# A change to a kernel

A Trainium2 kernel in raw Bass. Each change is traced through the code before it is run; then its result is given, and at the end why.

## The inputs

The reference program's inputs, by name, type and shape:

~~~text
x: float32 [96, 1024]
src: int32 [1632]
dst: int32 [1632]
edge_type_5: int32 [1632]
L0_gnn_edge_type_weights: float32 [4]
L0_gnn_wq: float32 [1024, 1024]
L0_gnn_bq: float32 [1024]
L0_gnn_wk: float32 [1024, 1024]
L0_gnn_bk: float32 [1024]
L0_gnn_wv: float32 [1024, 1024]
L0_gnn_bv: float32 [1024]
L0_gnn_wiq: float32 [1024, 1024]
L0_gnn_biq: float32 [1024]
L0_gnn_wik: float32 [1024, 1024]
L0_gnn_bik: float32 [1024]
L0_gnn_wiv: float32 [1024, 1024]
L0_gnn_biv: float32 [1024]
L0_gnn_wo: float32 [1024, 1024]
L0_gnn_bo: float32 [1024]
L1_gnn_W_self0: float32 [1024, 1024]
L1_gnn_W_neigh0: float32 [1024, 1024]
L1_gnn_b0: float32 [1024]
L1_gnn_W_self1: float32 [1024, 1024]
L1_gnn_W_neigh1: float32 [1024, 1024]
L1_gnn_b1: float32 [1024]
L2_gnn_W: float32 [1024, 1024]
L2_gnn_b: float32 [1024]
L3_gnn_W1: float32 [1024, 256]
L3_gnn_b1: float32 [256]
L3_gnn_W2: float32 [256, 1024]
L3_gnn_b2: float32 [1024]
~~~

## The kernel

This version passes the check below. Parts that the changes do not touch are left out, as marked.

~~~python
import concourse.bass as bass
from concourse import mybir
from contextlib import ExitStack
N, D, F = 96, 1024, 256
P = 128
KC = D // P
H, DH = 16, 64
NE, EC = 1632, 17
HB = D // 2
HC = KC // 2
TW = HC * N
SR, BR = 44, 76
LN_EPS = 1e-5
SCALE = 1.0 / DH ** 0.5
NO_EDGE = -1.0e30
TRI = 32768.0
UNITS, UNIT = 50, 2 * D
RAW, RING = 5, 10
DIRECT_UNITS = (20, 21, 22)
Q, K, V, Q2, K2, V2, O, SAGE0, SAGE1, GCN2, GCN3A, GCN3B = range(12)
FIRST_UNIT = {Q: 0, K: 4, V: 8, Q2: 12, K2: 16, V2: 20, O: 24, SAGE0: 28, SAGE1: 36, GCN2: 44, GCN3A: 48, GCN3B: 49}
SPLIT = [g for g in range(2 * UNITS) if g // 2 not in DIRECT_UNITS]
PLACE = {g: s for s, g in enumerate(SPLIT)}
BY_DVE = 1
BEFORE = {i: sum(g < 2 * u for g in SPLIT) for i, u in FIRST_UNIT.items()}
EVENTS = [("h0T", 2), ("eqA", 2), ("eqB", 2), ("qT", 2), ("voids", 1), ("kT", 2), ("keyA", 2), ("keyB", 2),
          ("counts", 1), ("vT", 2), ("degrees", 1), ("q2T", 2), ("k2T", 2), ("scores0", 2), ("scores1", 2), ("probsT0", 2), ("probsT1", 2),
          ("headsT", 2), ("h1T", 2), ("mean1T", 2), ("rowsum", 1), ("hiddenT", 2), ("mean2T", 2), ("h2T", 2),
          ("h3T", 2), ("gT", 1)]
def bank_fills():
    count, out = [0] * 8, {}
    for t, (name, halves) in enumerate(EVENTS):
        for j in range(halves):
            b = 4 + 2 * (t % 2) + j
            count[b] += 1
            out[name, j] = (b, count[b])
    return out
FILL = bank_fills()
for _i in range(12):
    for _j in range(2):
        FILL[_i, _j] = (2 * (_i % 2) + _j, _i // 2 + 1)
WARM = {"h0T": 18, "h1T": 14, "hiddenT": 2, "h2T": 14, "h3T": 14}
PIECES = [(0, 5), (5, 9), (9, 13), (13, 17)]
ACT_HI = ["h0T", "qT", "kT", "vT", "headsT", "h1T", "mean1T", "hiddenT", "mean2T", "h2T", "h3T", "gT"]
HI_COUNT = {}
for _name in ACT_HI:
    for _j in range(1 if _name == "gT" else 2):
        HI_COUNT[_name, _j] = len(HI_COUNT) + 1
def gnn_kernel(nc, x_in, weights, biases, edges, edge_w, out):
    f32, f32r, bf16, i32 = mybir.dt.float32, mybir.dt.float32r, mybir.dt.bfloat16, mybir.dt.int32
    ALU, ACT, AX = mybir.AluOpType, mybir.ActivationFunctionType, mybir.AxisListType
    ctx = ExitStack()
    with ctx:
        def sb(name, shape, dt=f32):
            return ctx.enter_context(nc.sbuf_tensor(name, shape, dt))
        def sem(name):
            return ctx.enter_context(nc.semaphore(name))
        raw = sb("raw", [P, RAW, 2, D])
        w_hi = sb("w_hi", [P, RING, D], f32r)
        w_lo = sb("w_lo", [P, RING, D], f32r)
        x = sb("x", [N, D])
        h = sb("h", [N, D])
        ev = sb("ev", [N, 2, D])
        a_hi = sb("a_hi", [P, 3, KC, N], f32r)
        a_lo = sb("a_lo", [P, 3, KC, N], f32r)
        vT = sb("vT", [P, KC, N])
        q2T = sb("q2T", [P, KC, N])
        k2T = sb("k2T", [P, KC, N])
        S = sb("S", [N, EC, N])
        PT = sb("PT", [N, EC, N])
# ... lines 71 to 75 left out
        b_parts = sb("b_parts", [BR, D], f32r)
        b_raw = ev[0:BR, 1, :]
# ... lines 78 to 81 left out
        ident = sb("ident", [N, N])
# ... lines 83 to 94 left out
        key = sb("key", [N, EC])
# ... lines 96 to 103 left out
        C = sb("C", [N, 2, N])
# ... lines 105 to 107 left out
        A1T = sb("A1T", [N, N])
        A2T = sb("A2T", [N, N])
        A3T = sb("A3T", [N, N])
        atmp = sb("atmp", [N, 4, N])
        stats = sb("stats", [N, 2, 6])
        mv = sb("mv", [N, 2])
        lnc = sb("lnc", [N, 3])
        nmax = sb("nmax", [N, 2, H])
        rsum = sb("rsum", [N, 2, H])
        psum = [ctx.enter_context(nc.psum_tensor(f"bank{b}", [P, HB], f32)) for b in range(8)]
        x_loaded = [sem(f"x_loaded{j}") for j in range(2)]
        edges_loaded, biases_loaded, ew_loaded = sem("edges_loaded"), sem("biases_loaded"), sem("ew_loaded")
        raw_loaded = [sem(f"raw_loaded{r}") for r in range(RAW)]
        raw_used = [sem(f"raw_used{r}") for r in range(RAW)]
        hi_ready = sem("hi_ready")
        first_hi = sem("first_hi")
        ring_free = sem("ring_free")
        full = [sem(f"full{b}") for b in range(8)]
        drained = [sem(f"drained{b}") for b in range(8)]
        act_hi = sem("act_hi")
        normed = sem("normed")
        var_ready, std_ready, coef_ready = sem("var_ready"), sem("std_ready"), sem("coef_ready")
        cleared, bias_hi, bias_lo = sem("cleared"), sem("bias_hi"), sem("bias_lo")
        warm_ready, sel_f_ready, sel_ready, ident_ready = sem("warm_ready"), sem("sel_f_ready"), sem("sel_ready"), sem("ident_ready")
        diag_ready, tri_ready, live_ready = sem("diag_ready"), sem("tri_ready"), sem("live_ready")
# ... lines 133 to 135 left out
        A1_ready, A23_ready = sem("A1_ready"), sem("A23_ready")
# ... lines 137 to 139 left out
        def tcols(j):
            return slice(j * HC, (j + 1) * HC)
        def hcols(j):
            return slice(j * HB, (j + 1) * HB)
        def tview(b, rows=P, k=HC):
            return psum[b][0:rows, 0:k * N].rearrange("p (c n) -> p c n", n=N)
        block = ctx.enter_context(nc.Block())
        @block.sync
        def _(sp):
            for j in range(2):
                sp.dma_start(x[:, hcols(j)], x_in[:, hcols(j)]).then_inc(x_loaded[j], 16)
            def load(u, r):
                sp.dma_start(raw[:, r, :, :].rearrange("p c n -> p (c n)"), weights[u]).then_inc(raw_loaded[r], 16)
            for r in range(RAW):
                load(r, r)
            with sp.Fori(1, UNITS // RAW) as turn:
                for r in range(RAW):
                    sp.wait_ge(raw_used[r], turn * 2)
                    load(turn * RAW + r, r)
            for j in range(2):
                sp.wait_ge(out_ready, j + 1)
                sp.dma_start(out[:, hcols(j)], x[:, hcols(j)]).then_inc(stored, 16)
            sp.wait_ge(stored, 32)
# ... lines 163 to 165 left out
            def step(ins):
                steps[0] += 1
                ins.then_inc(pool_step, 1)
                pool.wait_ge(pool_step, steps[0])
# ... lines 170 to 243 left out
        def _(act):
            a = nc.scalar
            steps, done = [0], [BY_DVE]
            def step(ins):
                steps[0] += 1
                ins.then_inc(act_step, 1)
                act.wait_ge(act_step, steps[0])
            def weights_hi(upto):
                while done[0] < min(upto, len(SPLIT)):
                    s = done[0]
                    u, c = divmod(SPLIT[s], 2)
                    if c == 0 or s == BY_DVE:
                        act.wait_ge(raw_loaded[u % RAW], 16 * (u // RAW + 1))
                    if s >= RING:
                        act.wait_ge(ring_free, s - RING + 1)
                    a.activation(w_hi[:, s % RING, :], raw[:, u % RAW, c, :], ACT.Copy).then_inc(hi_ready, 1)
                    done[0] += 1
            def wait_full(key):
                b, n = FILL[key]
                act.wait_ge(full[b], n)
                return b
            def copy_out(i, halves=(0, 1), func=ACT.Copy, cols=HB):
                for j in halves:
                    b = wait_full((i, j))
                    a.activation(ev[:, i % 2, j * HB:j * HB + cols], psum[b][0:N, 0:cols], func)\
                        .then_inc(drained[b], 1)
            def acts_hi(name, slot, halves=2, k=HC):
                for j in range(halves):
                    b = wait_full((name, j))
                    a.activation(a_hi[:, slot, j * HC:j * HC + k, :], tview(b, k=k), ACT.Copy).then_inc(act_hi, 1)
            def transposed_out(name, j, tile):
                b = wait_full((name, j))
                a.activation(tile[:, tcols(j), :], tview(b), ACT.Copy).then_inc(drained[b], 1)
            def norm(layer):
                act.wait_ge(var_ready, layer + 1)
                a.activation(lnc[:, 0:1], mv[:, 1:2], ACT.Sqrt).then_inc(std_ready, 1)
                act.wait_ge(coef_ready, layer + 1)
                for j in range(2):
                    a.activation(h[:, hcols(j)], x[:, hcols(j)], ACT.Relu, bias=lnc[:, 2:3], scale=lnc[:, 1:2])\
                        .then_inc(normed, 1)
            act.dma_start(edges_i[:, :, :], edges).then_inc(edges_loaded, 16)
            act.dma_start(ew[:, :], edge_w.to_broadcast([N, 4])).then_inc(ew_loaded, 16)
            act.wait_ge(cleared, 1)
            for p in (0, 32, 64):
                act.dma_start(b_raw[p:p + 12, :], biases).then_inc(biases_loaded, 16)
            act.wait_ge(biases_loaded, 48)
            a.activation(b_parts[:, :], b_raw, ACT.Copy).then_inc(bias_hi, 1)
            act.wait_ge(sel_f_ready, 1)
            a.activation(sel[:, :, :], sel_f, ACT.Copy).then_inc(sel_ready, 1)
            norm(0)
            acts_hi("h0T", 0)
            weights_hi(BEFORE[K] + 2)
            copy_out(Q)
            weights_hi(BEFORE[V])
# ... lines 298 to 306 left out
            step(a.activation(ews[:, 1, :], ews[:, 0, :], ACT.Exp, scale=-1.0))
            step(a.activation(ews[:, 2, :], ews[:, 1, :], ACT.Ln, bias=1.0))
            weights_hi(BEFORE[K2])
            b = wait_full(("vT", 0))
            a.activation(vT[:, 0:4, :], tview(b), ACT.Copy).then_inc(drained[b], 1)
            b = wait_full(("vT", 1))
            step(a.activation(vT[:, 4:6, :], tview(b)[:, 0:2, :], ACT.Copy))
            a.activation(a_hi[:, 0, 6:8, :], tview(b)[:, 2:4, :], ACT.Copy).then_inc(act_hi, 2)
            weights_hi(BEFORE[K2] + 2)
            copy_out(Q2)
            weights_hi(BEFORE[V2])
            transposed_out("q2T", 0, q2T)
            transposed_out("q2T", 1, q2T)
            weights_hi(BEFORE[V2] + 1)
            copy_out(K2)
            transposed_out("k2T", 0, k2T)
            weights_hi(BEFORE[V2] + 2)
            for p in range(4):
                act.wait_ge(max_ready, p + 1)
                for hh in range(4 * p, 4 * p + 4):
                    a.activation(S[:, hh, :], S[:, hh, :], ACT.Exp, bias=nmax[:, 1, hh:hh + 1],
                                 accum_out=rsum[:, 0, hh:hh + 1]).then_inc(exp_ready, 1)
                weights_hi(BEFORE[O] + p)
            copy_out(V2, (0,))
            for p in (0, 2):
                b = wait_full((f"probsT{p // 2}", p % 2))
                a.activation(PT[:, 4 * p:4 * p + 4, :], tview(b, N), ACT.Copy).then_inc(drained[b], 1)
            acts_hi("headsT", 1)
            weights_hi(BEFORE[SAGE0] + 3)
# ... lines 336 to 351 left out
            weights_hi(BEFORE[GCN3A] + 3)
            norm(3)
            acts_hi("h3T", 1)
            weights_hi(len(SPLIT))
            copy_out(GCN3A, (0,), ACT.Relu, F)
            acts_hi("gT", 2, 1, 2)
        @block.vector
        def _(dve):
            v = nc.vector
            steps, done = [0], [0]
            def step(ins):
                steps[0] += 1
                ins.then_inc(dve_step, 1)
                dve.wait_ge(dve_step, steps[0])
            def weights_lo(upto):
                while done[0] < min(upto, len(SPLIT)):
                    s = done[0]
                    u, c = divmod(SPLIT[s], 2)
                    if s < BY_DVE:
                        dve.wait_ge(first_hi, s + 1)
                    else:
                        dve.wait_ge(hi_ready, s - BY_DVE + 1)
                    v.tensor_tensor(w_lo[:, s % RING, :], raw[:, u % RAW, c, :], w_hi[:, s % RING, :].bitcast(f32),
                                    ALU.subtract).then_inc(raw_used[u % RAW], 1)
                    done[0] += 1
            def wait_full(key):
                b, n = FILL[key]
                dve.wait_ge(full[b], n)
                return b
            def copy_out(i, j):
                b = wait_full((i, j))
                v.tensor_copy(ev[:, i % 2, hcols(j)], psum[b][0:N, :]).then_inc(drained[b], 1)
            def acts_lo(name, slot, halves=2, k=HC):
                for j in range(halves):
                    b, _ = FILL[name, j]
                    dve.wait_ge(act_hi, HI_COUNT[name, j])
                    v.tensor_tensor(a_lo[:, slot, j * HC:j * HC + k, :], tview(b, k=k),
                                    a_hi[:, slot, j * HC:j * HC + k, :].bitcast(f32), ALU.subtract)\
                        .then_inc(drained[b], 1)
            def transposed_out(name, j, tile):
                b = wait_full((name, j))
                v.tensor_copy(tile[:, tcols(j), :], tview(b)).then_inc(drained[b], 1)
            def residual(i):
                for j in range(2):
                    b = wait_full((i, j))
                    v.tensor_tensor(x[:, hcols(j)], psum[b][0:N, :], x[:, hcols(j)], ALU.add).then_inc(drained[b], 1)
                    dve.wait_ge(drained[b], FILL[i, j][1])
                    ins = v.bn_stats(stats[:, j, :], x[:, hcols(j)])
                    if j == 1:
                        step(ins)
                    else:
                        ins.then_inc(dve_step, 1)
                        steps[0] += 1
            def norm(layer):
                step(v.bn_aggr(mv[:, :], stats[:, :, :].rearrange("p a b -> p (a b)")))
                v.tensor_scalar(mv[:, 1:2], mv[:, 1:2], LN_EPS, None, ALU.add).then_inc(var_ready, 1)
                dve.wait_ge(std_ready, layer + 1)
                step(v.reciprocal(lnc[:, 1:2], lnc[:, 0:1]))
                v.scalar_tensor_tensor(lnc[:, 2:3], mv[:, 0:1], -1.0, lnc[:, 1:2], ALU.mult, ALU.mult)\
                    .then_inc(coef_ready, 1)
            v.memset(warm[:, :], 0.0).then_inc(warm_ready, 1)
            v.memset(b_raw, 0.0).then_inc(cleared, 1)
            v.memset(rs[:, :].bitcast(f32), 0.0).then_inc(cleared, 1)
            for j in range(2):
                dve.wait_ge(x_loaded[j], 16)
                step(v.bn_stats(stats[:, j, :], x[:, hcols(j)]))
            norm(0)
            dve.wait_ge(raw_loaded[0], 16)
            for s in range(BY_DVE):
                v.tensor_copy(w_hi[:, s, :], raw[:, 0, s, :]).then_inc(first_hi, 1)
            weights_lo(BY_DVE)
            acts_lo("h0T", 0)
            weights_lo(BEFORE[K] + 4)
            def mark_same(name, p):
                c0, c1 = PIECES[p]
                b = wait_full((name, p % 2))
                v.tensor_tensor(same[:, c0:c1, :], tview(b, N, c1 - c0),
                                pair[:, c0:c1].unsqueeze(2).to_broadcast([N, c1 - c0, N]), ALU.is_equal)\
                    .then_inc(drained[b], 1)
# ... lines 431 to 445 left out
            def last_keys(name, p):
                c0, c1 = PIECES[p]
                b = wait_full((name, p % 2))
                v.tensor_reduce(out=kmax[:, p, :], in_=tview(b, N, c1 - c0).rearrange("p c d -> p d c"), axis=AX.X,
                                op=ALU.max).then_inc(drained[b], 1)
# ... lines 451 to 467 left out
            b = wait_full(("counts", 0))
            v.tensor_copy(C[:, :, :], tview(b, N, 2)).then_inc(drained[b], 1)
            weights_lo(BEFORE[K2])
            b, _ = FILL["vT", 1]
            dve.wait_ge(act_hi, HI_COUNT["vT", 1])
            v.tensor_tensor(a_lo[:, 0, 6:8, :], tview(b)[:, 2:4, :], a_hi[:, 0, 6:8, :].bitcast(f32), ALU.subtract)\
                .then_inc(drained[b], 1)
            weights_lo(BEFORE[K2] + 4)
            b = wait_full(("degrees", 0))
            step(v.tensor_scalar(mdeg[:, 0, :], psum[b][0:N, 0:N], 1.0, None, ALU.max))
            v.reciprocal(mdeg[:, 1, :], mdeg[:, 0, :]).then_inc(mdeg_ready, 1)
            v.tensor_scalar(deg[:, :], psum[b][0:N, 0:2 * N + 2], 1.0, None, ALU.add).then_inc(drained[b], 1)
            weights_lo(BEFORE[V2] + 1)
            transposed_out("k2T", 1, k2T)
            weights_lo(BEFORE[V2] + 2)
            dve.wait_ge(mask_ready, 1)
            for p in range(4):
                name = f"scores{p // 2}"
                b = wait_full((name, p % 2))
                heads = slice(4 * p, 4 * p + 4)
                v.scalar_tensor_tensor(S[:, heads, :], tview(b, N), SCALE,
                                       mask[:, :].unsqueeze(1).to_broadcast([N, 4, N]), ALU.mult, ALU.add)\
                    .then_inc(drained[b], 1)
                dve.wait_ge(drained[b], FILL[name, p % 2][1])
                step(v.reduce_max(nmax[:, 0, heads], S[:, heads, :], AX.X))
                v.tensor_scalar(nmax[:, 1, heads], nmax[:, 0, heads], -1.0, None, ALU.mult).then_inc(max_ready, 1)
            for p in range(4):
                weights_lo(BEFORE[O] + p)
                heads = slice(4 * p, 4 * p + 4)
                dve.wait_ge(exp_ready, 4 * p + 4)
                step(v.reciprocal(rsum[:, 1, heads], rsum[:, 0, heads]))
                v.tensor_tensor(S[:, heads, :], S[:, heads, :],
# ... lines 500 to 506 left out
            acts_lo("headsT", 1)
            weights_lo(BEFORE[SAGE0] + 2)
            residual(O)
            norm(1)
            weights_lo(BEFORE[SAGE0] + 4)
            acts_lo("h1T", 2)
            acts_lo("mean1T", 0)
# ... lines 514 to 526 left out
            acts_lo("mean2T", 2)
            weights_lo(BEFORE[GCN2] + 2)
            residual(SAGE1)
            norm(2)
            weights_lo(BEFORE[GCN2] + 4)
            acts_lo("h2T", 0)
            weights_lo(BEFORE[GCN3A] + 2)
            residual(GCN2)
            norm(3)
            weights_lo(BEFORE[GCN3A] + 3)
            acts_lo("h3T", 1)
            weights_lo(len(SPLIT))
            acts_lo("gT", 2, 1, 2)
            for j in range(2):
                b = wait_full((GCN3B, j))
                v.tensor_tensor(x[:, hcols(j)], psum[b][0:N, :], x[:, hcols(j)], ALU.add).then_inc(out_ready, 1)
        @block.tensor
        def _(pe):
            t = nc.tensor
            owed = [False]
            def refill(key):
                b, n = FILL[key]
                if n > 1:
                    pe.wait_ge(drained[b], n - 1)
                return b
            def wait_drained(key):
                b, n = FILL[key]
                pe.wait_ge(drained[b], n)
            def bias(i):
                halves, cols = (1, F) if i == GCN3A else (2, HB)
                for j in range(halves):
                    b = refill((i, j))
                    if i == GCN2:
                        if j == 0:
                            wait_drained(("rowsum", 0))
                        lhs, rows = rs[:, :], BR
                    else:
                        lhs, rows = sel[:, i, :], SR
                    ins = t.matmul(psum[b][0:N, 0:cols], lhs, b_parts[0:rows, j * HB:j * HB + cols], start=True,
                                   stop=False)
                    if owed[0]:
                        ins.then_inc(ring_free, 1)
                        owed[0] = False
            def keep_warm(name, count):
                b = refill((name, 0))
                for _ in range(count):
                    t.matmul(psum[b][0:N, :], warm[:, 0:N], warm[:, :], start=True, stop=True)
            def product(i, slot, ready, first=0, last=True, begin=0, end=KC):
                for k in range(begin, end):
                    if k % HC == 0:
                        wait_drained((ready, k // HC))
                    g = 2 * (FIRST_UNIT[i] + first) + k
                    u = g // 2
                    final = last and k == KC - 1
                    if u in DIRECT_UNITS:
                        pe.wait_ge(raw_loaded[u % RAW], 16 * (u // RAW + 1))
                        for j in range(2):
                            ins = t.matmul(psum[FILL[i, j][0]][0:N, :], vT[:, k, :], raw[:, u % RAW, g % 2, hcols(j)],
                                           start=False, stop=False)
                        ins.then_inc(raw_used[u % RAW], 1)
                        continue
                    s = PLACE[g]
                    r = s % RING
                    wait_split(g)
                    hi, lo = a_hi[:, slot, k, :], a_lo[:, slot, k, :]
                    order = ([(j, n) for j in range(2) for n in range(3)] if final else
                             [(0, 0), (1, 0), (0, 1), (1, 1), (0, 2), (1, 2)])
                    for j, n in order:
                        lhs, rhs = ((hi, w_hi), (hi, w_lo), (lo, w_hi))[n]
                        b = FILL[i, j][0]
                        ins = t.matmul(psum[b][0:N, :], lhs, rhs[:, r, hcols(j)], start=False, stop=final and n == 2)
                        if final and n == 2:
                            ins.then_inc(full[b], 1)
                    if final:
                        owed[0] = True
                    else:
                        ins.then_inc(ring_free, 1)
            def wait_split(g):
                u, c = divmod(g, 2)
                pe.wait_ge(raw_used[u % RAW], 2 * (u // RAW) + c + 1)
            def transpose(name, tile, j):
                b = refill((name, j))
                for c in range(HC):
                    k = j * HC + c
                    ins = t.transpose(psum[b][:, c * N:(c + 1) * N], tile[:, k * P:(k + 1) * P], ident[:, :])
                ins.then_inc(full[b], 1)
            def aggregate(name, tile, AT, halves=2, k=HC):
                for j in range(halves):
                    b = refill((name, j))
                    for c in range(k):
                        kk = j * HC + c
                        ins = t.matmul(psum[b][:, c * N:(c + 1) * N], tile[:, kk * P:(kk + 1) * P], AT[:, :],
                                       start=True, stop=True)
                    ins.then_inc(full[b], 1)
            def transpose_result(name, i):
                for j in range(2):
                    wait_drained((i, j))
                    transpose(name, ev[:, i % 2, :], j)
            def compare_pairs(name, p):
                c0, c1 = PIECES[p]
                b = refill((name, p % 2))
                o = psum[b][0:N, 0:(c1 - c0) * N]
                t.matmul(o, ones[:, :], diag[:, c0:c1, :].rearrange("p c n -> p (c n)"), start=True, stop=False)
                t.matmul(o.rearrange("p (c n) -> p c n", n=N), ident_b[:, :],
                         tri_b[:, :].unsqueeze(1).to_broadcast([N, c1 - c0, N]), start=False, stop=True)\
                    .then_inc(full[b], 1)
            def pair_keys(name, p):
                c0, c1 = PIECES[p]
                b = refill((name, p % 2))
                for c in range(c0, c1):
                    ins = t.matmul(psum[b][0:N, (c - c0) * N:(c - c0 + 1) * N], oh_src[:, c, :], oh_key[:, c, :],
                                   start=True, stop=True)
                ins.then_inc(full[b], 1)
            pe.wait_ge(warm_ready, 1)
            keep_warm("h0T", WARM["h0T"])
            pe.wait_ge(sel_ready, 1)
            pe.wait_ge(bias_lo, 1)
            bias(Q)
            pe.wait_ge(ident_ready, 1)
            for j in range(2):
                pe.wait_ge(normed, j + 1)
                transpose("h0T", h, j)
            product(Q, 0, "h0T")
            bias(K)
            product(K, 0, "h0T", end=2, last=False)
            pe.wait_ge(diag_ready, 1)
            pe.wait_ge(tri_ready, 1)
            for p in (0, 1):
# ... lines 655 to 659 left out
            transpose_result("qT", Q)
            product(K, 0, "h0T", begin=6)
            bias(V)
            product(V, 0, "h0T", end=1, last=False)
            for p, name in enumerate(("eqA", "eqA", "eqB", "eqB")):
                wait_drained((name, p % 2))
            b = refill(("voids", 0))
            for c in range(EC):
                ins = t.matmul(psum[b][0:N, c:c + 1], same[:, c, :], ones_b[:, :], start=True, stop=True)
            ins.then_inc(full[b], 1)
            product(V, 0, "h0T", begin=1, end=6, last=False)
            transpose_result("kT", K)
            product(V, 0, "h0T", begin=6)
            bias(Q2)
# ... lines 674 to 700 left out
            transpose_result("q2T", Q2)
            product(K2, 2, "kT", begin=6)
            bias(V2)
            product(V2, 0, "vT", end=1, last=False)
            transpose_result("k2T", K2)
            product(V2, 0, "vT", begin=1, end=2, last=False)
            for e in range(2):
                wait_drained(("q2T", e))
                wait_drained(("k2T", e))
                for j in range(2):
                    b = refill((f"scores{e}", j))
                    for c in range(HC):
                        rows, kk = slice(DH * j, DH * j + DH), HC * e + c
                        ins = t.matmul(psum[b][0:N, c * N:(c + 1) * N], q2T[rows, kk, :], k2T[rows, kk, :],
                                       start=True, stop=True)
                    ins.then_inc(full[b], 1)
            product(V2, 0, "vT", begin=2)
            bias(O)
            for p in range(4):
                name = f"probsT{p // 2}"
# ... lines 721 to 737 left out
            product(O, 1, "headsT")
            bias(SAGE0)
            keep_warm("h1T", WARM["h1T"])
            for j in range(2):
                pe.wait_ge(normed, 2 + j + 1)
                transpose("h1T", h, j)
            pe.wait_ge(A1_ready, 1)
            aggregate("mean1T", h, A1T)
            product(SAGE0, 2, "h1T", last=False, end=4)
            pe.wait_ge(A23_ready, 1)
            b = refill(("rowsum", 0))
            t.matmul(psum[b][0:12, 0:N], bcol[:, :], A2T[:, :], start=True, stop=True).then_inc(full[b], 1)
            product(SAGE0, 2, "h1T", last=False, begin=4)
            product(SAGE0, 0, "mean1T", first=4)
            bias(SAGE1)
            keep_warm("hiddenT", WARM["hiddenT"])
            transpose_result("hiddenT", SAGE0)
            aggregate("mean2T", ev[:, SAGE0 % 2, :], A1T)
            product(SAGE1, 1, "hiddenT", last=False)
            product(SAGE1, 2, "mean2T", first=4)
            bias(GCN2)
            keep_warm("h2T", WARM["h2T"])
            pe.wait_ge(normed, 6)
            aggregate("h2T", h, A2T)
            product(GCN2, 0, "h2T")
            bias(GCN3A)
            keep_warm("h3T", WARM["h3T"])
            pe.wait_ge(A23_ready, 2)
            pe.wait_ge(normed, 8)
            aggregate("h3T", h, A3T)
            b = FILL[GCN3A, 0][0]
            for k in range(KC):
                g = 2 * FIRST_UNIT[GCN3A] + k // 4
                if k % 4 == 0:
                    wait_drained(("h3T", k // HC))
                    wait_split(g)
                r, c = PLACE[g] % RING, slice((k % 4) * F, (k % 4 + 1) * F)
                for n, (lhs, rhs) in enumerate(((a_hi, w_hi), (a_hi, w_lo), (a_lo, w_hi))):
                    ins = t.matmul(psum[b][0:N, 0:F], lhs[:, 1, k, :], rhs[:, r, c], start=False,
                                   stop=(k == KC - 1 and n == 2))
            ins.then_inc(full[b], 1)
            bias(GCN3B)
            wait_drained((GCN3A, 0))
            aggregate("gT", ev[:, GCN3A % 2, :], A3T, 1, 2)
            wait_drained(("gT", 0))
            for k in range(2):
                wait_split(2 * FIRST_UNIT[GCN3B] + k)
            for j in range(2):
                b = FILL[GCN3B, j][0]
                for k in range(2):
                    r = PLACE[2 * FIRST_UNIT[GCN3B] + k] % RING
                    for n, (lhs, rhs) in enumerate(((a_hi, w_hi), (a_hi, w_lo), (a_lo, w_hi))):
                        ins = t.matmul(psum[b][0:N, :], lhs[:, 2, k, :], rhs[:, r, hcols(j)], start=False,
                                       stop=(k == 1 and n == 2))
                ins.then_inc(full[b], 1)
WEIGHTS = [("L0_gnn_wq", True), ("L0_gnn_wk", True), ("L0_gnn_wv", True), ("L0_gnn_wiq", True), ("L0_gnn_wik", True),
# ... lines 794 to 796 left out
BIASES = ["L0_gnn_bq", "L0_gnn_bk", "L0_gnn_bv", "L0_gnn_biq", "L0_gnn_bik", "L0_gnn_biv", "L0_gnn_bo", "L1_gnn_b0",
          "L1_gnn_b1", "L2_gnn_b", "L3_gnn_b1", "L3_gnn_b2"]
def kernel(**inputs):
# ... lines 800 to 806 left out
        rows, cols = w.shape
# ... lines 808 to 810 left out
    biases = np.zeros((12, D), np.float32)
# ... lines 812 to 820 left out
    args = [nc.dram_tensor(f"in_{k}", a.shape, mybir.dt.from_np(a.dtype), kind="ExternalInput").ap()
            for k, a in arrays.items()]
    args.append(nc.dram_tensor("out_x", (N, D), mybir.dt.float32, kind="ExternalOutput").ap())
# ... lines 824 to 827 left out
~~~

## The check

Each version is built for the chip and then run in the instruction-level simulator with its race detector on. The run must end, and the outputs must be finite and agree with the reference within bounds. A version can fail by a data race, a semaphore race, a deadlock, NaN or inf, wrong values, a read of memory that it has not written, or a refusal by the build. The simulator fills memory that was never written with NaN and refuses most reads of bytes that still belong to an earlier tile.

## Change 1, to the kernel above

~~~diff
--- before.py
+++ after.py
@@ -16,13 +16,11 @@
 TRI = 32768.0
 UNITS, UNIT = 50, 2 * D
 RAW, RING = 5, 10
-DIRECT_UNITS = (20, 21, 22)
 Q, K, V, Q2, K2, V2, O, SAGE0, SAGE1, GCN2, GCN3A, GCN3B = range(12)
 FIRST_UNIT = {Q: 0, K: 4, V: 8, Q2: 12, K2: 16, V2: 20, O: 24, SAGE0: 28, SAGE1: 36, GCN2: 44, GCN3A: 48, GCN3B: 49}
-SPLIT = [g for g in range(2 * UNITS) if g // 2 not in DIRECT_UNITS]
-PLACE = {g: s for s, g in enumerate(SPLIT)}
+CHUNKS = 2 * UNITS
 BY_DVE = 1
-BEFORE = {i: sum(g < 2 * u for g in SPLIT) for i, u in FIRST_UNIT.items()}
+BEFORE = {i: 2 * u for i, u in FIRST_UNIT.items()}
 EVENTS = [("h0T", 2), ("eqA", 2), ("eqB", 2), ("qT", 2), ("voids", 1), ("kT", 2), ("keyA", 2), ("keyB", 2),
           ("counts", 1), ("vT", 2), ("degrees", 1), ("q2T", 2), ("k2T", 2), ("scores0", 2), ("scores1", 2), ("probsT0", 2), ("probsT1", 2),
           ("headsT", 2), ("h1T", 2), ("mean1T", 2), ("rowsum", 1), ("hiddenT", 2), ("mean2T", 2), ("h2T", 2),
@@ -63,7 +61,6 @@
         ev = sb("ev", [N, 2, D])
         a_hi = sb("a_hi", [P, 3, KC, N], f32r)
         a_lo = sb("a_lo", [P, 3, KC, N], f32r)
-        vT = sb("vT", [P, KC, N])
         q2T = sb("q2T", [P, KC, N])
         k2T = sb("k2T", [P, KC, N])
         S = sb("S", [N, EC, N])
@@ -111,7 +108,9 @@
         atmp = sb("atmp", [N, 4, N])
         stats = sb("stats", [N, 2, 6])
         mv = sb("mv", [N, 2])
-        lnc = sb("lnc", [N, 3])
+        std = sb("std", [N, 2])
+        eps = sb("eps", [N, 1])
+        scaled_m = sb("scaled_m", [N, 2, N])
         nmax = sb("nmax", [N, 2, H])
         rsum = sb("rsum", [N, 2, H])
         psum = [ctx.enter_context(nc.psum_tensor(f"bank{b}", [P, HB], f32)) for b in range(8)]
@@ -125,8 +124,9 @@
         full = [sem(f"full{b}") for b in range(8)]
         drained = [sem(f"drained{b}") for b in range(8)]
         act_hi = sem("act_hi")
-        normed = sem("normed")
-        var_ready, std_ready, coef_ready = sem("var_ready"), sem("std_ready"), sem("coef_ready")
+        centered = sem("centered")
+        scaled = sem("scaled")
+        var_ready, std_ready = sem("var_ready"), sem("std_ready")
         cleared, bias_hi, bias_lo = sem("cleared"), sem("bias_hi"), sem("bias_lo")
         warm_ready, sel_f_ready, sel_ready, ident_ready = sem("warm_ready"), sem("sel_f_ready"), sem("sel_ready"), sem("ident_ready")
         diag_ready, tri_ready, live_ready = sem("diag_ready"), sem("tri_ready"), sem("live_ready")
@@ -148,6 +148,9 @@
         def _(sp):
             for j in range(2):
                 sp.dma_start(x[:, hcols(j)], x_in[:, hcols(j)]).then_inc(x_loaded[j], 16)
+            sp.wait_ge(cleared, 1)
+            for p in (0, 32, 64):
+                sp.dma_start(b_raw[p:p + 12, :], biases).then_inc(biases_loaded, 16)
             def load(u, r):
                 sp.dma_start(raw[:, r, :, :].rearrange("p c n -> p (c n)"), weights[u]).then_inc(raw_loaded[r], 16)
             for r in range(RAW):
@@ -249,9 +252,9 @@
                 ins.then_inc(act_step, 1)
                 act.wait_ge(act_step, steps[0])
             def weights_hi(upto):
-                while done[0] < min(upto, len(SPLIT)):
+                while done[0] < min(upto, CHUNKS):
                     s = done[0]
-                    u, c = divmod(SPLIT[s], 2)
+                    u, c = divmod(s, 2)
                     if c == 0 or s == BY_DVE:
                         act.wait_ge(raw_loaded[u % RAW], 16 * (u // RAW + 1))
                     if s >= RING:
@@ -276,22 +279,17 @@
                 a.activation(tile[:, tcols(j), :], tview(b), ACT.Copy).then_inc(drained[b], 1)
             def norm(layer):
                 act.wait_ge(var_ready, layer + 1)
-                a.activation(lnc[:, 0:1], mv[:, 1:2], ACT.Sqrt).then_inc(std_ready, 1)
-                act.wait_ge(coef_ready, layer + 1)
-                for j in range(2):
-                    a.activation(h[:, hcols(j)], x[:, hcols(j)], ACT.Relu, bias=lnc[:, 2:3], scale=lnc[:, 1:2])\
-                        .then_inc(normed, 1)
+                a.activation(std[:, 0:1], mv[:, 1:2], ACT.Sqrt, bias=eps[:, :]).then_inc(std_ready, 1)
             act.dma_start(edges_i[:, :, :], edges).then_inc(edges_loaded, 16)
             act.dma_start(ew[:, :], edge_w.to_broadcast([N, 4])).then_inc(ew_loaded, 16)
-            act.wait_ge(cleared, 1)
-            for p in (0, 32, 64):
-                act.dma_start(b_raw[p:p + 12, :], biases).then_inc(biases_loaded, 16)
+            act.wait_ge(cleared, 3)
+            norm(0)
+            acts_hi("h0T", 0)
+            weights_hi(3)
             act.wait_ge(biases_loaded, 48)
             a.activation(b_parts[:, :], b_raw, ACT.Copy).then_inc(bias_hi, 1)
             act.wait_ge(sel_f_ready, 1)
             a.activation(sel[:, :, :], sel_f, ACT.Copy).then_inc(sel_ready, 1)
-            norm(0)
-            acts_hi("h0T", 0)
             weights_hi(BEFORE[K] + 2)
             copy_out(Q)
             weights_hi(BEFORE[V])
@@ -307,26 +305,23 @@
             step(a.activation(ews[:, 1, :], ews[:, 0, :], ACT.Exp, scale=-1.0))
             step(a.activation(ews[:, 2, :], ews[:, 1, :], ACT.Ln, bias=1.0))
             weights_hi(BEFORE[K2])
-            b = wait_full(("vT", 0))
-            a.activation(vT[:, 0:4, :], tview(b), ACT.Copy).then_inc(drained[b], 1)
-            b = wait_full(("vT", 1))
-            step(a.activation(vT[:, 4:6, :], tview(b)[:, 0:2, :], ACT.Copy))
-            a.activation(a_hi[:, 0, 6:8, :], tview(b)[:, 2:4, :], ACT.Copy).then_inc(act_hi, 2)
+            acts_hi("vT", 0)
             weights_hi(BEFORE[K2] + 2)
             copy_out(Q2)
             weights_hi(BEFORE[V2])
             transposed_out("q2T", 0, q2T)
             transposed_out("q2T", 1, q2T)
-            weights_hi(BEFORE[V2] + 1)
+            weights_hi(BEFORE[V2] + 2)
             copy_out(K2)
+            weights_hi(BEFORE[V2] + 3)
             transposed_out("k2T", 0, k2T)
-            weights_hi(BEFORE[V2] + 2)
+            weights_hi(BEFORE[V2] + 5)
             for p in range(4):
                 act.wait_ge(max_ready, p + 1)
                 for hh in range(4 * p, 4 * p + 4):
                     a.activation(S[:, hh, :], S[:, hh, :], ACT.Exp, bias=nmax[:, 1, hh:hh + 1],
                                  accum_out=rsum[:, 0, hh:hh + 1]).then_inc(exp_ready, 1)
-                weights_hi(BEFORE[O] + p)
+                weights_hi(BEFORE[V2] + 6 + 2 * p)
             copy_out(V2, (0,))
             for p in (0, 2):
                 b = wait_full((f"probsT{p // 2}", p % 2))
@@ -352,7 +347,7 @@
             weights_hi(BEFORE[GCN3A] + 3)
             norm(3)
             acts_hi("h3T", 1)
-            weights_hi(len(SPLIT))
+            weights_hi(CHUNKS)
             copy_out(GCN3A, (0,), ACT.Relu, F)
             acts_hi("gT", 2, 1, 2)
         @block.vector
@@ -364,9 +359,9 @@
                 ins.then_inc(dve_step, 1)
                 dve.wait_ge(dve_step, steps[0])
             def weights_lo(upto):
-                while done[0] < min(upto, len(SPLIT)):
+                while done[0] < min(upto, CHUNKS):
                     s = done[0]
-                    u, c = divmod(SPLIT[s], 2)
+                    u, c = divmod(s, 2)
                     if s < BY_DVE:
                         dve.wait_ge(first_hi, s + 1)
                     else:
@@ -402,20 +397,27 @@
                     else:
                         ins.then_inc(dve_step, 1)
                         steps[0] += 1
-            def norm(layer):
-                step(v.bn_aggr(mv[:, :], stats[:, :, :].rearrange("p a b -> p (a b)")))
-                v.tensor_scalar(mv[:, 1:2], mv[:, 1:2], LN_EPS, None, ALU.add).then_inc(var_ready, 1)
+            def norm(layer, matrices):
+                v.bn_aggr(mv[:, :], stats[:, :, :].rearrange("p a b -> p (a b)")).then_inc(var_ready, 1)
+                dve.wait_ge(var_ready, layer + 1)
+                v.tensor_scalar(h[:, hcols(0)], x[:, hcols(0)], mv[:, 0:1], 0.0, ALU.subtract, ALU.max)\
+                    .then_inc(centered, 1)
                 dve.wait_ge(std_ready, layer + 1)
-                step(v.reciprocal(lnc[:, 1:2], lnc[:, 0:1]))
-                v.scalar_tensor_tensor(lnc[:, 2:3], mv[:, 0:1], -1.0, lnc[:, 1:2], ALU.mult, ALU.mult)\
-                    .then_inc(coef_ready, 1)
+                step(v.reciprocal(std[:, 1:2], std[:, 0:1]))
+                for n, M in enumerate(matrices):
+                    v.tensor_scalar(scaled_m[:, n, :], M[:, :], std[:, 1:2], None, ALU.mult).then_inc(scaled, 1)
+                    if n == 0:
+                        v.tensor_scalar(h[:, hcols(1)], x[:, hcols(1)], mv[:, 0:1], 0.0, ALU.subtract, ALU.max)\
+                            .then_inc(centered, 1)
+            v.memset(b_raw, 0.0).then_inc(cleared, 1)
             v.memset(warm[:, :], 0.0).then_inc(warm_ready, 1)
-            v.memset(b_raw, 0.0).then_inc(cleared, 1)
             v.memset(rs[:, :].bitcast(f32), 0.0).then_inc(cleared, 1)
+            v.memset(eps[:, :], LN_EPS).then_inc(cleared, 1)
             for j in range(2):
                 dve.wait_ge(x_loaded[j], 16)
                 step(v.bn_stats(stats[:, j, :], x[:, hcols(j)]))
-            norm(0)
+            dve.wait_ge(ident_ready, 1)
+            norm(0, (ident,))
             dve.wait_ge(raw_loaded[0], 16)
             for s in range(BY_DVE):
                 v.tensor_copy(w_hi[:, s, :], raw[:, 0, s, :]).then_inc(first_hi, 1)
@@ -468,18 +470,15 @@
             b = wait_full(("counts", 0))
             v.tensor_copy(C[:, :, :], tview(b, N, 2)).then_inc(drained[b], 1)
             weights_lo(BEFORE[K2])
-            b, _ = FILL["vT", 1]
-            dve.wait_ge(act_hi, HI_COUNT["vT", 1])
-            v.tensor_tensor(a_lo[:, 0, 6:8, :], tview(b)[:, 2:4, :], a_hi[:, 0, 6:8, :].bitcast(f32), ALU.subtract)\
-                .then_inc(drained[b], 1)
+            acts_lo("vT", 0)
             weights_lo(BEFORE[K2] + 4)
             b = wait_full(("degrees", 0))
             step(v.tensor_scalar(mdeg[:, 0, :], psum[b][0:N, 0:N], 1.0, None, ALU.max))
             v.reciprocal(mdeg[:, 1, :], mdeg[:, 0, :]).then_inc(mdeg_ready, 1)
             v.tensor_scalar(deg[:, :], psum[b][0:N, 0:2 * N + 2], 1.0, None, ALU.add).then_inc(drained[b], 1)
-            weights_lo(BEFORE[V2] + 1)
+            weights_lo(BEFORE[V2] + 3)
             transposed_out("k2T", 1, k2T)
-            weights_lo(BEFORE[V2] + 2)
+            weights_lo(BEFORE[V2] + 4)
             dve.wait_ge(mask_ready, 1)
             for p in range(4):
                 name = f"scores{p // 2}"
@@ -492,7 +491,7 @@
                 step(v.reduce_max(nmax[:, 0, heads], S[:, heads, :], AX.X))
                 v.tensor_scalar(nmax[:, 1, heads], nmax[:, 0, heads], -1.0, None, ALU.mult).then_inc(max_ready, 1)
             for p in range(4):
-                weights_lo(BEFORE[O] + p)
+                weights_lo(BEFORE[V2] + 5 + 2 * p)
                 heads = slice(4 * p, 4 * p + 4)
                 dve.wait_ge(exp_ready, 4 * p + 4)
                 step(v.reciprocal(rsum[:, 1, heads], rsum[:, 0, heads]))
@@ -507,7 +506,8 @@
             acts_lo("headsT", 1)
             weights_lo(BEFORE[SAGE0] + 2)
             residual(O)
-            norm(1)
+            dve.wait_ge(A1_ready, 1)
+            norm(1, (ident, A1T))
             weights_lo(BEFORE[SAGE0] + 4)
             acts_lo("h1T", 2)
             acts_lo("mean1T", 0)
@@ -527,15 +527,16 @@
             acts_lo("mean2T", 2)
             weights_lo(BEFORE[GCN2] + 2)
             residual(SAGE1)
-            norm(2)
+            dve.wait_ge(A23_ready, 2)
+            norm(2, (A2T,))
             weights_lo(BEFORE[GCN2] + 4)
             acts_lo("h2T", 0)
             weights_lo(BEFORE[GCN3A] + 2)
             residual(GCN2)
-            norm(3)
+            norm(3, (A3T,))
             weights_lo(BEFORE[GCN3A] + 3)
             acts_lo("h3T", 1)
-            weights_lo(len(SPLIT))
+            weights_lo(CHUNKS)
             acts_lo("gT", 2, 1, 2)
             for j in range(2):
                 b = wait_full((GCN3B, j))
@@ -552,7 +553,7 @@
             def wait_drained(key):
                 b, n = FILL[key]
                 pe.wait_ge(drained[b], n)
-            def bias(i):
+            def bias(i, opens=True):
                 halves, cols = (1, F) if i == GCN3A else (2, HB)
                 for j in range(halves):
                     b = refill((i, j))
@@ -562,7 +563,7 @@
                         lhs, rows = rs[:, :], BR
                     else:
                         lhs, rows = sel[:, i, :], SR
-                    ins = t.matmul(psum[b][0:N, 0:cols], lhs, b_parts[0:rows, j * HB:j * HB + cols], start=True,
+                    ins = t.matmul(psum[b][0:N, 0:cols], lhs, b_parts[0:rows, j * HB:j * HB + cols], start=opens,
                                    stop=False)
                     if owed[0]:
                         ins.then_inc(ring_free, 1)
@@ -571,36 +572,51 @@
                 b = refill((name, 0))
                 for _ in range(count):
                     t.matmul(psum[b][0:N, :], warm[:, 0:N], warm[:, :], start=True, stop=True)
-            def product(i, slot, ready, first=0, last=True, begin=0, end=KC):
-                for k in range(begin, end):
-                    if k % HC == 0:
+            def wait_high(key):
+                pe.wait_ge(act_hi, HI_COUNT[key])
+            def product(i, slot, ready, first=0, last=True, begin=0, end=KC, opens=False):
+                g0 = 2 * (FIRST_UNIT[i] + first)
+                banks = [FILL[i, j][0] for j in range(2)]
+                def term(k, n, j, start=False, stop=False):
+                    lhs, rhs = ((a_hi, w_hi), (a_hi, w_lo), (a_lo, w_hi))[n]
+                    return t.matmul(psum[banks[j]][0:N, :], lhs[:, slot, k, :], rhs[:, (g0 + k) % RING, hcols(j)],
+                                    start=start, stop=stop)
+                k = begin
+                while k < end:
+                    if k % HC == 0 and k > 0:
                         wait_drained((ready, k // HC))
-                    g = 2 * (FIRST_UNIT[i] + first) + k
-                    u = g // 2
-                    final = last and k == KC - 1
-                    if u in DIRECT_UNITS:
-                        pe.wait_ge(raw_loaded[u % RAW], 16 * (u // RAW + 1))
+                    if k == 0:
+                        wait_high((ready, 0))
+                        for kk in (0, 1):
+                            wait_split(g0 + kk)
+                            for n in (0, 1):
+                                for j in range(2):
+                                    term(kk, n, j, start=opens and kk == n == 0)
+                        wait_drained((ready, 0))
+                        for kk in (0, 1):
+                            for j in range(2):
+                                ins = term(kk, 2, j)
+                            ins.then_inc(ring_free, 1)
+                        k += 2
+                    elif last and k == KC - 2:
+                        for kk in (k, k + 1):
+                            wait_split(g0 + kk)
                         for j in range(2):
-                            ins = t.matmul(psum[FILL[i, j][0]][0:N, :], vT[:, k, :], raw[:, u % RAW, g % 2, hcols(j)],
-                                           start=False, stop=False)
-                        ins.then_inc(raw_used[u % RAW], 1)
-                        continue
-                    s = PLACE[g]
-                    r = s % RING
-                    wait_split(g)
-                    hi, lo = a_hi[:, slot, k, :], a_lo[:, slot, k, :]
-                    order = ([(j, n) for j in range(2) for n in range(3)] if final else
-                             [(0, 0), (1, 0), (0, 1), (1, 1), (0, 2), (1, 2)])
-                    for j, n in order:
-                        lhs, rhs = ((hi, w_hi), (hi, w_lo), (lo, w_hi))[n]
-                        b = FILL[i, j][0]
-                        ins = t.matmul(psum[b][0:N, :], lhs, rhs[:, r, hcols(j)], start=False, stop=final and n == 2)
-                        if final and n == 2:
-                            ins.then_inc(full[b], 1)
-                    if final:
+                            for kk in (k, k + 1):
+                                for n in range(3):
+                                    ins = term(kk, n, j, stop=(kk == KC - 1 and n == 2))
+                                if kk == k and j == 1:
+                                    ins.then_inc(ring_free, 1)
+                            ins.then_inc(full[banks[j]], 1)
                         owed[0] = True
+                        k += 2
                     else:
+                        wait_split(g0 + k)
+                        for n in range(3):
+                            for j in range(2):
+                                ins = term(k, n, j)
                         ins.then_inc(ring_free, 1)
+                        k += 1
             def wait_split(g):
                 u, c = divmod(g, 2)
                 pe.wait_ge(raw_used[u % RAW], 2 * (u // RAW) + c + 1)
@@ -610,13 +626,15 @@
                     k = j * HC + c
                     ins = t.transpose(psum[b][:, c * N:(c + 1) * N], tile[:, k * P:(k + 1) * P], ident[:, :])
                 ins.then_inc(full[b], 1)
-            def aggregate(name, tile, AT, halves=2, k=HC):
+            def aggregate(name, tile, AT, halves=2, k=HC, layer=None):
                 for j in range(halves):
+                    if layer is not None:
+                        pe.wait_ge(centered, 2 * layer + j + 1)
                     b = refill((name, j))
                     for c in range(k):
                         kk = j * HC + c
-                        ins = t.matmul(psum[b][:, c * N:(c + 1) * N], tile[:, kk * P:(kk + 1) * P], AT[:, :],
-                                       start=True, stop=True)
+                        ins = t.matmul(psum[b][:, c * N:(c + 1) * N], tile[:, kk * P:(kk + 1) * P], AT, start=True,
+                                       stop=True)
                     ins.then_inc(full[b], 1)
             def transpose_result(name, i):
                 for j in range(2):
@@ -639,14 +657,14 @@
                 ins.then_inc(full[b], 1)
             pe.wait_ge(warm_ready, 1)
             keep_warm("h0T", WARM["h0T"])
+            pe.wait_ge(scaled, 1)
+            aggregate("h0T", h, scaled_m[:, 0, :], layer=0)
+            product(Q, 0, "h0T", end=6, last=False, opens=True)
             pe.wait_ge(sel_ready, 1)
             pe.wait_ge(bias_lo, 1)
-            bias(Q)
+            bias(Q, opens=False)
+            product(Q, 0, "h0T", begin=6)
             pe.wait_ge(ident_ready, 1)
-            for j in range(2):
-                pe.wait_ge(normed, j + 1)
-                transpose("h0T", h, j)
-            product(Q, 0, "h0T")
             bias(K)
             product(K, 0, "h0T", end=2, last=False)
             pe.wait_ge(diag_ready, 1)
@@ -660,14 +678,14 @@
             transpose_result("qT", Q)
             product(K, 0, "h0T", begin=6)
             bias(V)
-            product(V, 0, "h0T", end=1, last=False)
+            product(V, 0, "h0T", end=2, last=False)
             for p, name in enumerate(("eqA", "eqA", "eqB", "eqB")):
                 wait_drained((name, p % 2))
             b = refill(("voids", 0))
             for c in range(EC):
                 ins = t.matmul(psum[b][0:N, c:c + 1], same[:, c, :], ones_b[:, :], start=True, stop=True)
             ins.then_inc(full[b], 1)
-            product(V, 0, "h0T", begin=1, end=6, last=False)
+            product(V, 0, "h0T", begin=2, end=6, last=False)
             transpose_result("kT", K)
             product(V, 0, "h0T", begin=6)
             bias(Q2)
@@ -701,9 +719,9 @@
             transpose_result("q2T", Q2)
             product(K2, 2, "kT", begin=6)
             bias(V2)
-            product(V2, 0, "vT", end=1, last=False)
+            product(V2, 0, "vT", end=2, last=False)
             transpose_result("k2T", K2)
-            product(V2, 0, "vT", begin=1, end=2, last=False)
+            product(V2, 0, "vT", begin=2, end=3, last=False)
             for e in range(2):
                 wait_drained(("q2T", e))
                 wait_drained(("k2T", e))
@@ -714,7 +732,7 @@
                         ins = t.matmul(psum[b][0:N, c * N:(c + 1) * N], q2T[rows, kk, :], k2T[rows, kk, :],
                                        start=True, stop=True)
                     ins.then_inc(full[b], 1)
-            product(V2, 0, "vT", begin=2)
+            product(V2, 0, "vT", begin=3)
             bias(O)
             for p in range(4):
                 name = f"probsT{p // 2}"
@@ -738,11 +756,10 @@
             product(O, 1, "headsT")
             bias(SAGE0)
             keep_warm("h1T", WARM["h1T"])
-            for j in range(2):
-                pe.wait_ge(normed, 2 + j + 1)
-                transpose("h1T", h, j)
-            pe.wait_ge(A1_ready, 1)
-            aggregate("mean1T", h, A1T)
+            pe.wait_ge(scaled, 2)
+            aggregate("h1T", h, scaled_m[:, 0, :], layer=1)
+            pe.wait_ge(scaled, 3)
+            aggregate("mean1T", h, scaled_m[:, 1, :])
             product(SAGE0, 2, "h1T", last=False, end=4)
             pe.wait_ge(A23_ready, 1)
             b = refill(("rowsum", 0))
@@ -752,40 +769,39 @@
             bias(SAGE1)
             keep_warm("hiddenT", WARM["hiddenT"])
             transpose_result("hiddenT", SAGE0)
-            aggregate("mean2T", ev[:, SAGE0 % 2, :], A1T)
+            aggregate("mean2T", ev[:, SAGE0 % 2, :], A1T[:, :])
             product(SAGE1, 1, "hiddenT", last=False)
             product(SAGE1, 2, "mean2T", first=4)
             bias(GCN2)
             keep_warm("h2T", WARM["h2T"])
-            pe.wait_ge(normed, 6)
-            aggregate("h2T", h, A2T)
+            pe.wait_ge(scaled, 4)
+            aggregate("h2T", h, scaled_m[:, 0, :], layer=2)
             product(GCN2, 0, "h2T")
             bias(GCN3A)
             keep_warm("h3T", WARM["h3T"])
-            pe.wait_ge(A23_ready, 2)
-            pe.wait_ge(normed, 8)
-            aggregate("h3T", h, A3T)
+            pe.wait_ge(scaled, 5)
+            aggregate("h3T", h, scaled_m[:, 0, :], layer=3)
             b = FILL[GCN3A, 0][0]
             for k in range(KC):
                 g = 2 * FIRST_UNIT[GCN3A] + k // 4
-                if k % 4 == 0:
+                if k % HC == 0:
                     wait_drained(("h3T", k // HC))
                     wait_split(g)
-                r, c = PLACE[g] % RING, slice((k % 4) * F, (k % 4 + 1) * F)
+                r, c = g % RING, slice((k % 4) * F, (k % 4 + 1) * F)
                 for n, (lhs, rhs) in enumerate(((a_hi, w_hi), (a_hi, w_lo), (a_lo, w_hi))):
                     ins = t.matmul(psum[b][0:N, 0:F], lhs[:, 1, k, :], rhs[:, r, c], start=False,
                                    stop=(k == KC - 1 and n == 2))
             ins.then_inc(full[b], 1)
             bias(GCN3B)
             wait_drained((GCN3A, 0))
-            aggregate("gT", ev[:, GCN3A % 2, :], A3T, 1, 2)
+            aggregate("gT", ev[:, GCN3A % 2, :], A3T[:, :], 1, 2)
             wait_drained(("gT", 0))
             for k in range(2):
                 wait_split(2 * FIRST_UNIT[GCN3B] + k)
             for j in range(2):
                 b = FILL[GCN3B, j][0]
                 for k in range(2):
-                    r = PLACE[2 * FIRST_UNIT[GCN3B] + k] % RING
+                    r = (2 * FIRST_UNIT[GCN3B] + k) % RING
                     for n, (lhs, rhs) in enumerate(((a_hi, w_hi), (a_hi, w_lo), (a_lo, w_hi))):
                         ins = t.matmul(psum[b][0:N, :], lhs[:, 2, k, :], rhs[:, r, hcols(j)], start=False,
                                        stop=(k == 1 and n == 2))
~~~

### Trace

1. Hunks in order.
- Constants: `DIRECT_UNITS`, `SPLIT`, `PLACE` go, `CHUNKS = 100`, `BEFORE[i] = 2*u`.
- Buffers: `vT` and `lnc` go; `std [N,2]`, `eps [N,1]`, `scaled_m [N,2,N]` come.
- Semaphores: `normed`, `coef_ready` go; `centered`, `scaled` come.
- SP: takes the bias DMAs.
- ACT: plain chunk indices, short `norm`, startup reordered, `vT` through `acts_hi`, new `weights_hi` limits around V2.
- DVE: `norm(layer, matrices)` writes `h` and `scaled_m`; memsets reordered; `acts_lo("vT", 0)`; new limits; waits on `ident_ready`, `A1_ready`, `A23_ready`.
- PE: `bias(opens)`, rewritten `product`, `aggregate` with `layer` and an AP operand, normalisation transposes become matmuls.

2. Normalisation values. Old `h` is relu((x-mean)*rstd). New `h` is max(x-mean, 0), and row m of the matrix is multiplied by `std[:, 1:2]`. The matmul sums h[m,p]*M[m,n]*rstd[m]; rstd is positive, so it leaves the relu alone. With M = `ident` this is the transpose, and with A1T, A2T, A3T the old aggregates. The epsilon now enters as the Sqrt bias. Values agree up to rounding.

3. Semaphores of `norm`. Layer 0 gives `centered` 1, `scaled` 1, `centered` 2. Layer 1 gives 3, `scaled` 2, 4, `scaled` 3. Layer 2 ends at `scaled` 4, `centered` 6; layer 3 at 5 and 8. PE waits `scaled` 1; 2 and 3; 4; 5, and `2*layer+j+1` = 1,2; 3,4; 5,6; 7,8. All match, and DVE alone increments both.

4. Same-engine hazards on DVE. The Trainium skill's VectorE page says a [P,1] statistic is read stale without a semaphore. `bn_aggr` increments `var_ready`, and `dve.wait_ge(var_ready, layer + 1)` precedes the use of `mv[:, 0:1]`. The reciprocal is in `step`. `stats` is covered by the steps in `residual`, and x half 1 by the `drained` wait. ACT reads `mv` before `std_ready`, which DVE waits on, so the next `bn_aggr` cannot overtake it. Each is closed by its wait.

5. Is `h` or `scaled_m` rewritten while PE reads? `norm(1)` follows `residual(O)`, whose `full` comes after the h0T matmuls on PE. `norm(2)` follows SAGE1, after mean1T; `norm(3)` follows GCN2, after h2T. PE matmuls complete in order, so those reads are over.

6. First readers. `eps` is the third `cleared` increment and ACT does `act.wait_ge(cleared, 3)`. `b_raw` is now the first memset, so `sp.wait_ge(cleared, 1)` covers it before the DMAs; `rs` stays the second increment. The DMAs still total 48 on `biases_loaded`. `ident` is waited on by DVE. PE's direct `A1_ready` wait is gone, but mean2T's A1T read follows `scaled` 3, which DVE issued after waiting on `A1_ready`. That order is transitive.

7. Startup cycle? ACT: Sqrt, `acts_hi("h0T")`, chunks 1 and 2, then biases, sel, then up to chunk 9. DVE: ident, `norm(0)`, chunk 0, `acts_lo("h0T")`, then up to chunk 11. PE: h0T, then k=0,1 needs `act_hi` 1 and splits 0,1; DVE provides 1 after h0T's low parts. k=2..5 need chunks that ACT makes after `bias_hi` and sel. Behind those earlier ACT steps `bias_hi` waits only for SP's DMAs, so no printed cycle. Pool's program is left out: if it waited for `bias_hi` before making `ident`, DVE would stall. The printed lines do not show that order and it is not guessed at.

8. Accumulation for Q. `start=opens and kk == n == 0` sets the flag on the first write of each of banks 0 and 1, for j=0 and j=1. `bias(Q, opens=False)` adds in the same rows 0-95 and columns. The final pair ends at k=7. No second opening clears the partial sum. Other products still open with `bias`.

9. `product` by hand. k=0: wait `act_hi` for half 0, splits g0 and g0+1, four hi matmuls each, then `wait_drained((ready, 0))`, low parts, two `ring_free`. k=2,3 are single; k=4 waits for half 1; k=5 single; k=6 with `last` does the pair, one `ring_free` after chunk 6's j=1 terms, `full` for each bank, and `owed` for chunk 7. With `last=False`, k=6,7 go to the single branch. In total eight increments, the last by the next `bias`. Printed calls with `end=1` became `end=2` for V and V2, and `begin=1` became 2 or 3, so no chunk repeats. Calls in lines 655-659 and 674-700 are left out.

10. Ring addresses. Chunk g is in slot g % 10; SAGE0's second part has g0 = 64, slot 4; GCN3A uses 96, 97 in slots 6, 7; GCN3B 98, 99. `raw_used` is now DVE's only, two per unit, matching `wait_split` and SP's `turn * 2`.

11. The V2 stretch. `BEFORE[K2]`=32, `[V2]`=40, `[O]`=48.
- ACT runs to 40, drains q2T, to 42 (chunk 41 needs `ring_free` 32, given by `bias(K2)`), copies K2, to 43, drains k2T half 0, to 45.
- DVE runs to 43, which covers K2's 38, 39 first, then k2T half 1, to 44.
- PE needs 40, 41 for V2's pair, then k2T, then 42 before the scores: all supplied.
- ACT after exponents: 46, 48, 50, 52. Chunk 49 needs `ring_free` 40 (`bias(V2)`), chunk 51 needs 42, V2's first pair. Both come before scores on PE.
- DVE: 45, 47, 49, 51, each within ACT's reach; PE's V2 needs 47, made at the third trip.
- `weights_hi(59)`: chunk 58 needs 49, O's chunk 48, whose pair needs splits 48, 49 and headsT, already made.
No cycle.

12. vT slot. `acts_hi("vT", 0)` overwrites slot 0, all eight columns. Its last reader is V's product, finished before V could be copied and transposed; K2 uses slot 2. `HI_COUNT` for vT is 7, 8, as two single increments instead of one of 2. `acts_lo` gives each bank one `drained`, the same count as before.

13. Tails of later layers. Chunk 98 needs `ring_free` 89, GCN2's first chunk, whose pair needs 88, 89; DVE's `weights_lo(92)` covers these before `acts_lo("h2T")`. Chunk 99 needs 90. DVE's wait for `A23_ready` 2 comes earlier than PE's did; Pool's and some ACT producers are left out, so only the printed side can be checked, and no printed producer waits on `norm(2)`.

14. Operands and space. `tensor_scalar` takes an fp32 [N,1] scalar and an immediate 0.0, all in SBUF starting at partition 0; `scaled_m[:, 0, :]` is a plain [96,96] fp32 moving operand. All printed `aggregate` calls pass APs. `vT` frees 3072 bytes per partition against about 780 added, so space shrinks.

15. Weighing. No fault appears in the printed lines. The riskiest new access is the read of `a_hi` before the low parts exist, closed by `wait_high((ready, 0))`. The remaining doubt is a deadlock through unseen Pool order or unseen `product` calls. The forecast is a pass.

Verdict before the run: it passes the check (chance of passing: 80 in 100).

### Result

The version passed the check.

## Why change 1 passed

A near version deadlocked:

~~~text
DeadlockException: Deadlock detected!
simulate(): machine quiescent with 40 timeline(s) still parked — deadlock:
  core 0 I-1552: parked on SemWait { wait: SyncWait { sync_type: semaphore, id: 110, ant_name: Some("raw_used0"), wait_mode: sem_ge_imm, wait_value: Some(10), wait_reg: None }, receive_overhead_ns: 29 }
  core 0 I-2252: parked on SemWait { wait: SyncWait { sync_type: semaphore, id: 110, ant_name: Some("raw_used0"), wait_mode: sem_ge_reg, wait_value: None, wait_reg: Some("SP_tmp_68") }, receive_overhead_ns: 0 }
[cut]
~~~

From that version to this one:

~~~diff
--- before.py
+++ after.py
@@ -312,8 +312,9 @@
             transposed_out("q2T", 0, q2T)
             transposed_out("q2T", 1, q2T)
-            weights_hi(BEFORE[V2] + 1)
+            weights_hi(BEFORE[V2] + 2)
             copy_out(K2)
+            weights_hi(BEFORE[V2] + 3)
             transposed_out("k2T", 0, k2T)
-            weights_hi(BEFORE[V2] + 2)
+            weights_hi(BEFORE[V2] + 5)
             for p in range(4):
                 act.wait_ge(max_ready, p + 1)
@@ -321,5 +322,5 @@
                     a.activation(S[:, hh, :], S[:, hh, :], ACT.Exp, bias=nmax[:, 1, hh:hh + 1],
                                  accum_out=rsum[:, 0, hh:hh + 1]).then_inc(exp_ready, 1)
-                weights_hi(BEFORE[O] + p)
+                weights_hi(BEFORE[V2] + 6 + 2 * p)
             copy_out(V2, (0,))
             for p in (0, 2):
@@ -476,7 +477,7 @@
             v.reciprocal(mdeg[:, 1, :], mdeg[:, 0, :]).then_inc(mdeg_ready, 1)
             v.tensor_scalar(deg[:, :], psum[b][0:N, 0:2 * N + 2], 1.0, None, ALU.add).then_inc(drained[b], 1)
-            weights_lo(BEFORE[V2] + 1)
+            weights_lo(BEFORE[V2] + 3)
             transposed_out("k2T", 1, k2T)
-            weights_lo(BEFORE[V2] + 2)
+            weights_lo(BEFORE[V2] + 4)
             dve.wait_ge(mask_ready, 1)
             for p in range(4):
@@ -491,5 +492,5 @@
                 v.tensor_scalar(nmax[:, 1, heads], nmax[:, 0, heads], -1.0, None, ALU.mult).then_inc(max_ready, 1)
             for p in range(4):
-                weights_lo(BEFORE[O] + p)
+                weights_lo(BEFORE[V2] + 5 + 2 * p)
                 heads = slice(4 * p, 4 * p + 4)
                 dve.wait_ge(exp_ready, 4 * p + 4)
~~~

The fragile place is the new `product`. At `k == 0` it runs `for kk in (0, 1)` with `wait_split(g0 + kk)`, so `product(V2, 0, "vT", end=2)` needs chunks 40 and 41 before PE issues `transpose_result("k2T", K2)`. This version supplies both first. ACT runs `weights_hi(BEFORE[V2] + 2)`, to chunk 41, before its k2T wait. DVE runs `weights_lo(BEFORE[V2] + 3)`, to chunk 42, before `transposed_out("k2T", 1, k2T)`.

The near version stopped both engines at `BEFORE[V2] + 1`, chunk 40, and then had them wait for k2T, which PE issues only after chunk 41. Chunk 41 is unit 20, `c` = 1, so its wait is `raw_used0` at 2*4+1+1 = 10, the printed value. I-1552 is likely that PE wait. I-2252 is likely SP's `turn * 2` wait at turn 5, a consequence; its value is not printed.

The rule comes from the code: a counted wait must be fed by work that does not sit behind a result that the waiter issues only after that wait. Changing only DVE's limit would still leave ACT on k2T before chunk 41 (not run). Chunk 42, needed before the scores, is also made before DVE's k2T wait.

On a chip. No chip run of this version is shown, and a pass in the simulator leaves that open.

The trace in hindsight. The forecast was right. Step 11 decided it, by following chunks 40, 41 and 42 through ACT, DVE and PE.

Step 7 is false in "k=2..5 need chunks that ACT makes after `bias_hi` and sel": `weights_hi(3)` makes chunk 2 before them, so only chunks 3 to 5 come after. Step 9 is false in "`begin=1` became 2 or 3": both printed `begin=1` became 2, and the 3 replaced `begin=2`. Neither changes the verdict.

Steps 7, 9 and 13 left Pool's program, unprinted `product` calls and unprinted ACT producers open. The pass settles that none of them deadlocks in the simulator.

To carry over. When a matmul loop is regrouped so that its first step consumes two weight chunks instead of one, recount for each producing engine the last chunk it makes before it waits on a result that the PE issues after that step.
